# A change to a kernel

A Trainium2 kernel in Tile for eight cores. Each change is traced through the code before it is run; then its result is given, and at the end why.

## The inputs

From the reference program:

~~~python
kernel_name = 'mk_decoder_preln_d1_seqx_r2_84d666'
~~~

The reference program's inputs, by name, type and shape, before any split over the cores:

~~~text
x: bfloat16 [16, 100, 512]
ctx_1024: bfloat16 [16, 722, 512]
L0_attn_WQ: bfloat16 [512, 2048]
L0_attn_bQ: bfloat16 [2048]
L0_attn_WK: bfloat16 [512, 512]
L0_attn_bK: bfloat16 [512]
L0_attn_WV: bfloat16 [512, 2048]
L0_attn_bV: bfloat16 [2048]
L0_attn_WO: bfloat16 [512, 512]
L0_attn_bO: bfloat16 [512]
L0_attn_sink_scalars: bfloat16 [64]
L0_attn_v_nulls: bfloat16 [64, 32]
L0_xattn_Wq: bfloat16 [512, 512]
L0_xattn_bq: bfloat16 [512]
L0_xattn_Wk: bfloat16 [512, 512]
L0_xattn_bk: bfloat16 [512]
L0_xattn_Wv: bfloat16 [512, 512]
L0_xattn_bv: bfloat16 [512]
L0_xattn_Wo: bfloat16 [512, 512]
L0_xattn_bo: bfloat16 [512]
L0_ffn_w_freq_real: bfloat16 [512, 512]
L0_ffn_w_freq_imag: bfloat16 [512, 512]
L0_ffn_bias: bfloat16 [512]
~~~

## The kernel

This version passes the check below.

~~~python
import numpy as np
import ml_dtypes
import concourse.bass as bass
from concourse import mybir
F32 = mybir.dt.float32
BF = mybir.dt.bfloat16
ALU = mybir.AluOpType
ACTF = mybir.ActivationFunctionType
AX = mybir.AxisListType
T = 100
KV = 722
HK = 361
NB = 2
BIG = float(2**40)
NEG = -30000.0
SCALE = float(1.0 / np.sqrt(np.float32(32.0)))
def input_shard_spec():
    ax = ("core_a", "core_b", "hbm")
    return {"x": (ax, None, None), "ctx_1024": (ax, None, None)}
def _tables():
    bf = ml_dtypes.bfloat16
    t = {}
    p = np.arange(128)
    rm = np.zeros((128, 128), np.float32)
    for i in range(64):
        rm[2 * i + 1, 2 * i] = -1.0
        rm[2 * i, 2 * i + 1] = 1.0
    bones = (p[:, None] // 32 == p[None, :] // 32).astype(np.float32)
    d = p % 32
    inv = 1.0 / 10000.0 ** (2.0 * (d // 2) / 32.0)
    ang = np.arange(T)[None, :] * inv[:, None]
    eye = np.eye(128, dtype=np.float32)
    t["pa"] = np.concatenate([eye, -eye, rm, bones, np.cos(ang), np.sin(ang)], 1).astype(np.float32).astype(bf)
    q = np.arange(T)[:, None]
    k = np.arange(T)[None, :]
    dist = q - k
    masks = np.stack([(dist >= g) & (dist < h) for h, g in [(16, 0), (128, 16), (128, 0)]], 0)
    mb = np.where(masks, 0.0, NEG)
    zb = np.where((~masks).any(-1), 0.0, NEG)
    t["pb"] = np.concatenate(
        [
            mb.transpose(1, 0, 2).reshape(T, 300),
            mb.transpose(2, 0, 1).reshape(T, 300),
            (~masks).astype(np.float32).transpose(2, 0, 1).reshape(T, 300),
            np.repeat(zb.T[:, :, None], 16, 2).reshape(T, 48),
        ],
        1,
    ).astype(np.float32).astype(bf)
    sel = np.zeros((33, 10, T), np.float32)
    for r, row in enumerate((0, 1, 2, 3, 4, 32, 5, 6, 7, 8)):
        sel[row, r, :] = 4.0 if r == 3 else 1.0
    t["sel"] = sel.astype(bf)
    ne = np.zeros((33, 48, 101), np.float32)
    for h in range(48):
        ne[h % 16, h, :] = -1.0
    t["negE"] = ne.astype(bf)
    n = np.arange(512)
    w = 2 * np.pi * ((n[:, None] * n[None, :]) % 512) / 512.0
    co, si = np.cos(w), np.sin(w)
    def cut(ms, width):
        a = np.stack([m.reshape(4, 128, 512 // width, width) for m in ms], 0)
        return a.transpose(3, 2, 1, 0, 4).reshape(512 // width, 128, -1).astype(np.float32).astype(bf)
    t["fq"] = cut([co, si, -co], 128)
    t["fm"] = cut([co, si], 256)
    return t
def kernel(tc, ins, outs):
    nc = tc.nc
    out = outs[0]
    dram = {k: nc.inline_tensor(v, name="tb_" + k) for k, v in _tables().items()}
    with (
        tc.sbuf_pool(name="const", bufs=1) as cp,
        tc.sbuf_pool(name="work", bufs=2) as wp,
        tc.sbuf_pool(name="topk", bufs=3) as kp,
        tc.psum_pool(name="ps", bufs=1) as pp,
    ):
        lane = {"mode": 0, "n": 0}
        def b1(shape, dtype=F32, name="b1", tag="bx"):
            if lane["mode"] == 0:
                tag = ("b1", "bx")[lane["n"] % 2]
                lane["n"] += 1
            full = pp.tile([128, 512] if dtype == F32 else [128, 1024], dtype, name=name, tag=tag, bufs=2)
            n = int(np.prod(shape[1:]))
            v = full[0 : shape[0], 0:n]
            if len(shape) == 3:
                v = v.rearrange("p (a b) -> p a b", a=shape[1])
            elif len(shape) == 4:
                v = v.rearrange("p (a b c) -> p a b c", a=shape[1], b=shape[2])
            return v
        def b2(name, tag):
            return pp.tile([128, 2, 512], F32, name=name, tag=tag, bufs=1)
        nc.scalar.preload_act_table_set("natural_log_exp_and_others")
        pid = nc.sync.partition_id()
        x_sb = cp.tile([T, NB, 512], BF, name="x_sb")
        nc.sync.dma_start(out=x_sb[:, 0, :], in_=ins["x"][0])
        def load_const(k, eng):
            a = dram[k]
            tl = cp.tile(list(a.shape), BF, name="c_" + k)
            eng.dma_start(out=tl[:], in_=a[:])
            return tl
        def load_w(name, c0, c1, tag, eng, slot=None):
            tl = cp.tile([128, 4, c1 - c0], BF, name=tag, tag=slot or tag)
            eng.dma_start(out=tl[:], in_=ins[name][:, c0:c1].rearrange("(c p) o -> p c o", p=128))
            return tl
        def tload_w(name, tag):
            tl = cp.tile([128, 4, 512], BF, name=tag)
            nc.sync.dma_start_transpose(out=tl[:], in_=ins[name][:, :])
            return tl
        brow = cp.tile([65, 512], BF, name="brow")
        nc.vector.memset(brow[:], 0.0)
        sel = cp.tile([65, 10, T], BF, name="c_sel")
        nc.vector.memset(sel[32:64], 0.0)
        nc.vector.memset(sel[64:65], 0.0)
        negE = cp.tile([65, 48, 101], BF, name="c_negE")
        nc.vector.memset(negE[32:64], 0.0)
        def brows(r0, name, nr, eng):
            eng.dma_start(out=brow[r0 : r0 + nr, :], in_=ins[name][0 : nr * 512].rearrange("(r o) -> r o", r=nr))
        pa = load_const("pa", nc.sync)
        nc.sync.dma_start(out=sel[0:33], in_=dram["sel"][:])
        brows(8, "L0_attn_bK", 1, nc.sync)
        brows(5, "L0_attn_bQ", 3, nc.sync)
        nc.sync.dma_start(out=x_sb[:, 1, :], in_=ins["x"][1])
        ident, nident, rot, bones = (pa[:, i * 128 : (i + 1) * 128] for i in range(4))
        cosT = pa[:, 512 : 512 + T]
        sinT = pa[:, 512 + T : 512 + 2 * T]
        wk = load_w("L0_attn_WK", 0, 512, "wk", nc.sync)
        wq = [load_w("L0_attn_WQ", 0, 512, "wq0", nc.sync)]
        pb = load_const("pb", nc.sync)
        wv = [load_w("L0_attn_WV", 0, 512, "wv0", nc.sync)]
        nc.sync.dma_start(out=negE[0:32], in_=dram["negE"][0:32])
        nc.sync.dma_start(out=negE[64:65], in_=dram["negE"][32:33])
        for i in (1, 2):
            wq.append(load_w("L0_attn_WQ", i * 512, (i + 1) * 512, f"wq{i}", nc.sync))
            wv.append(load_w("L0_attn_WV", i * 512, (i + 1) * 512, f"wv{i}", nc.sync))
        maskb = pb[:, 0:300].rearrange("p (a k) -> p a k", a=3)
        maskbT = pb[:, 300:600].rearrange("p (a k) -> p a k", a=3)
        nmaskT = pb[:, 600:900].rearrange("p (a k) -> p a k", a=3)
        zb = pb[:, 900:948]
        brows(0, "L0_attn_bV", 3, nc.scalar)
        brows(3, "L0_attn_bO", 1, nc.scalar)
        brows(4, "L0_ffn_bias", 1, nc.scalar)
        rowt = cp.tile([24, 128], BF, name="rowt")
        def rows(r0, name, n0, n1):
            nr = (n1 - n0) // 128
            nc.gpsimd.dma_start(
                out=rowt[r0 : r0 + nr, :], in_=ins[name][n0:n1].rearrange("(r p) -> r p", p=128)
            )
        va = [cp.tile([101, 48, 33], BF, name=f"va{b}") for b in range(NB)]
        nc.gpsimd.memset(va[0][:, :, 32:33], 1.0)
        sinkrow = cp.tile([65, 48], BF, name="sinkrow")
        nc.gpsimd.dma_start(out=sinkrow[64:65, :], in_=ins["L0_attn_sink_scalars"][0:48][None, :])
        sinkb = cp.tile([T, 48], BF, name="sinkb")
        nc.gpsimd.dma_start(out=sinkb[:], in_=ins["L0_attn_sink_scalars"][0:48].partition_broadcast(T))
        kz = [[cp.tile([128, 4, T], BF, name=f"kz{b}{j}") for j in range(4)] for b in range(NB)]
        for j in range(4):
            nc.gpsimd.memset(kz[0][j][:], 0.0)
        nc.gpsimd.dma_start(out=va[0][100:101, :, 0:32], in_=ins["L0_attn_v_nulls"][0:48, :][None, :, :])
        rows(0, "L0_xattn_bq", 0, 512)
        rows(4, "L0_xattn_bk", 0, 512)
        rows(8, "L0_xattn_bv", 0, 512)
        rows(12, "L0_attn_bV", 1536, 2048)
        nc.gpsimd.dma_start(
            out=rowt[16:20, :],
            in_=ins["L0_attn_v_nulls"][48:64, :].rearrange("(r j) d -> r (j d)", j=4),
        )
        nc.gpsimd.dma_start(
            out=rowt[20:24, :].rearrange("r (j d) -> r j d", d=32),
            in_=ins["L0_attn_sink_scalars"][48:64].rearrange("(r j) -> r j", j=4)[:, :, None].to_broadcast([4, 4, 32]),
        )
        ctxT = [cp.tile([128, 4, 736], BF, name=f"ctxT{b}") for b in range(NB)]
        xwkT = tload_w("L0_xattn_Wk", "xwkT")
        nc.sync.dma_start_transpose(out=ctxT[0][:, :, 0:720], in_=ins["ctx_1024"][0][0:720, :])
        xwqT = tload_w("L0_xattn_Wq", "xwqT")
        wv.append(load_w("L0_attn_WV", 1536, 2048, "wv3", nc.sync))
        wo = load_w("L0_attn_WO", 0, 512, "wo", nc.sync)
        xwvT = tload_w("L0_xattn_Wv", "xwvT")
        nc.sync.dma_start_transpose(out=ctxT[1][:, :, 0:720], in_=ins["ctx_1024"][1][0:720, :])
        xwoT = tload_w("L0_xattn_Wo", "xwoT")
        ctail = cp.tile([2, NB, 512], BF, name="ctail")
        nc.gpsimd.dma_start(out=ctail[:], in_=ins["ctx_1024"][:, 720:722, :].rearrange("b k c -> k b c"))
        xbo = cp.tile([33, 512], BF, name="xbo")
        nc.gpsimd.dma_start(out=xbo[32:33, :], in_=ins["L0_xattn_bo"][:][None, :])
        nc.gpsimd.dma_start(out=va[1][100:101, :, 0:32], in_=ins["L0_attn_v_nulls"][0:48, :][None, :, :])
        for j in range(4):
            nc.gpsimd.memset(kz[1][j][:], 0.0)
        nc.gpsimd.memset(va[1][:, :, 32:33], 1.0)
        pcol = cp.tile([128, 24], F32, name="pcol")
        bqs = cp.tile([128, 4], F32, name="bqs")
        zt = cp.tile([T, 48], F32, name="zt")
        c3a = cp.tile([128, 4], F32, name="c3a")
        o3c = cp.tile([128, 4], F32, name="o3c")
        def do_tanh(dst, src, tmp):
            nc.scalar.activation(out=tmp, in_=src, func=ACTF.Exp, scale=2.0)
            nc.vector.tensor_scalar(out=tmp, in0=tmp, scalar1=1.0, scalar2=None, op0=ALU.add)
            nc.vector.reciprocal(tmp, tmp)
            nc.vector.tensor_scalar(out=dst, in0=tmp, scalar1=-2.0, scalar2=1.0, op0=ALU.mult, op1=ALU.add)
        def prep_sinks():
            th1 = cp.tile([T, 48], F32, name="th1")
            do_tanh(zt[:], sinkb[:], th1[:])
            nc.vector.tensor_tensor(out=zt[:], in0=zt[:], in1=zb, op=ALU.max)
            th2 = cp.tile([65, 48], F32, name="th2")
            do_tanh(negE[64:65, :, 100], sinkrow[64:65, :], th2[64:65, :])
        def prep_cols():
            pt = b1([128, 24], BF, "pcol_ps")
            nc.tensor.transpose(pt, rowt[:], ident[0:24, 0:24])
            nc.vector.tensor_copy(out=pcol[:], in_=pt)
            nc.vector.tensor_scalar(out=bqs[:], in0=pcol[:, 0:4], scalar1=SCALE, scalar2=None, op0=ALU.mult)
            ts3 = cp.tile([128, 4], F32, name="ts3")
            th3 = cp.tile([128, 4], F32, name="th3")
            do_tanh(ts3[:], pcol[:, 20:24], th3[:])
            mx3 = cp.tile([128, 4], F32, name="mx3")
            nc.vector.tensor_scalar(out=mx3[:], in0=ts3[:], scalar1=0.0, scalar2=None, op0=ALU.max)
            nc.scalar.activation(out=c3a[:], in_=mx3[:], func=ACTF.Exp, scale=-1.0)
            c3b = cp.tile([128, 4], F32, name="c3b")
            nc.vector.tensor_sub(c3b[:], ts3[:], mx3[:])
            nc.scalar.activation(out=c3b[:], in_=c3b[:], func=ACTF.Exp)
            z3 = cp.tile([128, 4], F32, name="z3")
            nc.vector.scalar_tensor_tensor(out=z3[:], in0=c3a[:], scalar=float(T), in1=c3b[:], op0=ALU.mult, op1=ALU.add)
            nc.vector.reciprocal(z3[:], z3[:])
            nc.vector.tensor_mul(c3a[:], c3a[:], z3[:])
            nc.vector.tensor_mul(c3b[:], c3b[:], z3[:])
            nc.vector.scalar_tensor_tensor(out=o3c[:], in0=pcol[:, 12:16], scalar=float(T), in1=c3a[:], op0=ALU.mult, op1=ALU.mult)
            nc.vector.tensor_mul(c3b[:], c3b[:], pcol[:, 16:20])
            nc.vector.tensor_add(o3c[:], o3c[:], c3b[:])
        def layernorm(src, dst, nm):
            st = wp.tile([T, 6], F32, name="st" + nm, tag="lnst")
            mv = wp.tile([T, 2], F32, name="mv" + nm, tag="lnmv")
            rs = wp.tile([T, 1], F32, name="rs" + nm, tag="lnrs")
            nc.vector.bn_stats(out=st[:], in_=src)
            nc.vector.bn_aggr(out=mv[:], in_=st[:])
            nc.vector.tensor_scalar(out=rs[:], in0=mv[:, 1:2], scalar1=1e-5, scalar2=None, op0=ALU.add)
            nc.scalar.activation(out=rs[:], in_=rs[:], func=ACTF.Ln)
            nc.scalar.activation(out=rs[:], in_=rs[:], func=ACTF.Exp, scale=-0.5)
            nc.vector.tensor_scalar(
                out=dst, in0=src, scalar1=mv[:, 0:1], scalar2=rs[:, 0:1], op0=ALU.subtract, op1=ALU.mult
            )
        def transpose4(src, dst, nm):
            ps = b1([128, 4, T], BF, "tp" + nm)
            for c in range(4):
                nc.tensor.transpose(ps[:, c, :], src[:, c * 128 : (c + 1) * 128], ident[0:T, 0:T])
            nc.vector.tensor_copy(out=dst, in_=ps)
        epsq = cp.tile([128, 1], F32, name="epsq")
        nc.vector.memset(epsq[:], float(np.finfo(np.float32).eps))
        onec = cp.tile([128, 1], BF, name="onec")
        nc.vector.memset(onec[:], 1.0)
        xT = [cp.tile([128, 4, T], BF, name=f"xT{b}") for b in range(NB)]
        qh = [cp.tile([128, 12, T], BF, name=f"qh{b}") for b in range(NB)]
        mxT = [[cp.tile([65, T], BF, name=f"mxT{b}{r}") for r in range(3)] for b in range(NB)]
        for b in range(NB):
            for r in range(3):
                nc.gpsimd.memset(mxT[b][r][:], 0.0)
                nc.gpsimd.memset(mxT[b][r][64:65, :], 1.0)
        x1 = [cp.tile([T, 512], F32, name=f"x1_{b}") for b in range(NB)]
        xs = [cp.tile([128, 4], BF, name=f"xs{b}") for b in range(NB)]
        obs = [[None] * 3 for b in range(NB)]
        def xprep(b):
            xn = wp.tile([T, 512], BF, name="xn", tag="xn")
            layernorm(x_sb[:, b, :], xn[:], f"a{b}")
            transpose4(xn, xT[b][:], f"a{b}")
            ps = b1([128, 4], F32, "xsps")
            for c in range(4):
                nc.tensor.matmul(ps[:, c : c + 1], lhsT=xn[:, c * 128 : (c + 1) * 128], rhs=onec[0:T, :], start=True, stop=True)
            nc.vector.tensor_copy(out=xs[b][:], in_=ps)
            yield
        pend = {}
        def qk_a(b, w, row, un):
            ps = b1([128, 4, T], F32, "qkps")
            for g in range(4):
                for c in range(4):
                    nc.tensor.matmul(
                        ps[:, g, :], lhsT=w[:, c, g * 128 : (g + 1) * 128], rhs=xT[b][:, c, :], start=(c == 0), stop=False
                    )
                nc.tensor.matmul(
                    ps[:, g, :], lhsT=brow[:, g * 128 : (g + 1) * 128], rhs=sel[:, row, :], start=False, stop=True
                )
            a = wp.tile([128, 4, T], BF, name="qka", tag="qka", bufs=3)
            nc.scalar.copy(out=a[:], in_=ps)
            sq = wp.tile([128, 4, T], BF, name="qksq", tag="qksq", bufs=3)
            nc.scalar.activation(out=sq[:], in_=ps, func=ACTF.Square)
            pend[b, un] = (a, sq)
            yield
        def qk_b(b, un):
            a, sq = pend.pop((b, un))
            rt = b1([128, 4, T], F32, "rt")
            nc.tensor.matmul(rt, lhsT=rot, rhs=a[:], start=True, stop=True)
            ss = b1([128, 4, T], F32, "ss")
            nc.tensor.matmul(ss, lhsT=bones, rhs=sq[:], start=True, stop=True)
            rs = wp.tile([128, 4, T], F32, name="qkrs", tag="qkrs", bufs=2)
            if un is None:
                nc.scalar.activation(out=rs[:], in_=ss, func=ACTF.Ln)
            else:
                nc.scalar.activation(out=rs[:], in_=ss, func=ACTF.Ln, scale=1.0 / 32.0, bias=epsq[:, 0:1])
            rsb = wp.tile([128, 4, T], BF, name="qkrsb", tag="qkrsb", bufs=2)
            nc.scalar.activation(out=rsb[:], in_=rs[:], func=ACTF.Exp, scale=-0.5)
            c4 = cosT[:, None, :].to_broadcast([128, 4, T])
            s4 = sinT[:, None, :].to_broadcast([128, 4, T])
            t1 = wp.tile([128, 4, T], BF, name="qkt1", tag="qkt1", bufs=2)
            nc.vector.tensor_tensor(out=t1[:], in0=a[:], in1=c4, op=ALU.mult)
            t2 = wp.tile([128, 4, T], BF, name="qkt2", tag="qkt2", bufs=2)
            nc.vector.tensor_tensor(out=t2[:], in0=rt, in1=s4, op=ALU.mult)
            nc.vector.tensor_tensor(out=t1[:], in0=t1[:], in1=t2[:], op=ALU.add)
            if un is None:
                for j in range(4):
                    sl = slice(32 * j, 32 * j + 32)
                    eng = nc.gpsimd if b else nc.vector
                    eng.tensor_tensor(out=kz[b][j][sl], in0=t1[sl], in1=rsb[sl], op=ALU.mult)
            else:
                nc.vector.tensor_tensor(out=qh[b][:, un : un + 4, :], in0=t1[:], in1=rsb[:], op=ALU.mult)
            yield
        def values(b, br):
            ps = b1([T, 512], F32, "vps")
            for c in range(4):
                nc.tensor.matmul(ps, lhsT=xT[b][:, c, :], rhs=wv[br][:, c, :], start=(c == 0), stop=False)
            nc.tensor.matmul(ps, lhsT=sel[:, br, :], rhs=brow[:], start=False, stop=True)
            nc.scalar.copy(
                out=va[b][0:T, br * 16 : (br + 1) * 16, 0:32], in_=ps.rearrange("p (h d) -> p h d", d=32)
            )
            yield
        o3 = [cp.tile([128, 4], F32, name=f"o3{b}") for b in range(NB)]
        def branch3(b):
            ps = b1([128, 4], F32, "v3ps")
            for g in range(4):
                for c in range(4):
                    nc.tensor.matmul(
                        ps[:, g : g + 1], lhsT=wv[3][:, c, g * 128 : (g + 1) * 128], rhs=xs[b][:, c : c + 1],
                        start=(c == 0), stop=(c == 3),
                    )
            nc.vector.tensor_tensor(out=o3[b][:], in0=ps, in1=c3a[:], op=ALU.mult)
            nc.vector.tensor_tensor(out=o3[b][:], in0=o3[b][:], in1=o3c[:], op=ALU.add)
            yield
        e0s = {}
        def attn_s(b, br, wide):
            mxa = wp.tile([T, 16], F32, name="mxa", tag="mxa", bufs=2)
            step = 2 if wide else 1
            for g0 in range(0, 4, step):
                if wide:
                    full = b2("sps", ("s1", "s2")[g0 // 2])
                    pss = [full[0:T, w, 0 : 4 * T].rearrange("p (j t) -> p j t", j=4) for w in range(2)]
                else:
                    pss = [b1([T, 4, T], F32, "sps")]
                for w, ps in enumerate(pss):
                    g = g0 + w
                    nc.tensor.matmul(
                        ps, lhsT=ident[0:T, 0:T], rhs=maskb[:, br : br + 1, :].to_broadcast([T, 4, T]),
                        start=True, stop=False,
                    )
                    for j in range(4):
                        nc.tensor.matmul(
                            ps[:, j, :], lhsT=qh[b][:, br * 4 + g, :], rhs=kz[b][j][:, g, :], start=False, stop=(j == 3)
                        )
                if wide:
                    nc.vector.tensor_reduce(
                        out=mxa[:, g0 * 4 : g0 * 4 + 8].rearrange("p (w j) -> p w j", w=2),
                        in_=full[0:T, :, 0 : 4 * T].rearrange("p w (j t) -> p w j t", j=4), axis=AX.X, op=ALU.max,
                    )
                else:
                    nc.vector.tensor_reduce(out=mxa[:, g0 * 4 : g0 * 4 + 4], in_=pss[0], axis=AX.X, op=ALU.max)
                yield
            mxb = wp.tile([T, 16], BF, name="mxb", tag="mxb")
            nc.vector.tensor_tensor(out=mxb[:], in0=mxa[:], in1=zt[:, br * 16 : br * 16 + 16], op=ALU.max)
            pst = b1([16, T], BF, "mxtps")
            nc.tensor.transpose(pst, mxb[:], ident[0:T, 0:T])
            nc.vector.tensor_copy(out=mxT[b][br][0:16, :], in_=pst)
            e0 = wp.tile([T, 16], F32, name="e0", tag="e0", bufs=3)
            nc.scalar.activation(out=e0[:], in_=mxb[:], func=ACTF.Exp, scale=-1.0)
            e0s[b, br] = e0
            yield
        def attn_o(b, br):
            e0 = e0s.pop((b, br))
            ob = wp.tile([T, 16, 32], BF, name=f"ob{br}", tag=f"ob{br}", bufs=1)
            obs[b][br] = ob
            pts = []
            def st(g):
                un = br * 4 + g
                ps = b1([101, 4, T], F32, "stps")
                for j in range(4):
                    nc.tensor.matmul(
                        ps[:, j, :], lhsT=negE[:, un * 4 + j, :], rhs=mxT[b][br][:], start=(j == 0), stop=False,
                        skip_group_check=True,
                    )
                nc.tensor.matmul(
                    ps[0:T], lhsT=ident[0:T, 0:T], rhs=maskbT[:, br : br + 1, :].to_broadcast([T, 4, T]),
                    start=False, stop=False, skip_group_check=True,
                )
                for j in range(4):
                    nc.tensor.matmul(
                        ps[0:T, j, :], lhsT=kz[b][j][:, g, :], rhs=qh[b][:, un, :], start=False, stop=(j == 3),
                        skip_group_check=True,
                    )
                pt_ = wp.tile([101, 4, T], BF, name="pT", tag="pT", bufs=4)
                nc.scalar.activation(out=pt_[:], in_=ps, func=ACTF.Exp)
                pts.append(pt_)
            def u(hf):
                h0 = br * 16 + hf * 8
                ups = b1([T, 8, 33], F32, "ups")
                nc.tensor.matmul(ups, lhsT=nmaskT[:, br, :], rhs=va[b][0:T, h0 : h0 + 8, :], start=True, stop=True)
                eu = wp.tile([T, 8, 33], BF, name="eu", tag="eu", bufs=2)
                nc.vector.tensor_tensor(
                    out=eu[:], in0=ups, in1=e0[:, hf * 8 : hf * 8 + 8, None].to_broadcast([T, 8, 33]), op=ALU.mult
                )
                return eu
            def o(hf, eu):
                h0 = br * 16 + hf * 8
                ops = b1([T, 8, 33], F32, "ops")
                nc.tensor.matmul(ops, lhsT=ident[0:T, 0:T], rhs=eu[:], start=True, stop=False)
                for h in range(8):
                    nc.tensor.matmul(
                        ops[:, h, :], lhsT=pts[hf * 2 + h // 4][:, h % 4, :], rhs=va[b][:, h0 + h, :], start=False,
                        stop=(h == 7),
                    )
                rz = wp.tile([T, 8], F32, name="rz", tag="rz")
                nc.vector.reciprocal(rz[:], ops[:, :, 32])
                nc.vector.tensor_tensor(
                    out=ob[:, hf * 8 : hf * 8 + 8, :], in0=ops[:, :, 0:32],
                    in1=rz[:, :, None].to_broadcast([T, 8, 32]), op=ALU.mult,
                )
            eu0 = u(0)
            st(0)
            yield
            st(1)
            yield
            eu1 = u(1)
            st(2)
            yield
            o(0, eu0)
            st(3)
            yield
            o(1, eu1)
            yield
        def attn_end(b):
            ot = b1([128, 4, T], F32, "otps")
            for g in range(4):
                for br in range(3):
                    nc.tensor.matmul(
                        ot[:, g, :], lhsT=obs[b][br][:].rearrange("p h d -> p (h d)")[:, g * 128 : (g + 1) * 128],
                        rhs=ident[0:T, 0:T], start=(br == 0), stop=(br == 2),
                    )
            oT = wp.tile([128, 4, T], BF, name="oT", tag="oT")
            nc.vector.tensor_tensor(
                out=oT[:], in0=ot, in1=o3[b][:, :, None].to_broadcast([128, 4, T]), op=ALU.add
            )
            ps = b1([T, 512], F32, "wops")
            nc.tensor.matmul(ps, lhsT=sel[:, 3, :], rhs=brow[:], start=True, stop=False)
            for c in range(4):
                nc.tensor.matmul(ps, lhsT=oT[:, c, :], rhs=wo[:, c, :], start=False, stop=(c == 3))
            nc.vector.scalar_tensor_tensor(
                out=x1[b][:], in0=ps, scalar=0.25, in1=x_sb[:, b, :], op0=ALU.mult, op1=ALU.add
            )
            yield
        def self_attn(b, wide):
            yield from qk_a(b, wk, 9, None)
            yield from qk_a(b, wq[0], 6, 0)
            yield from qk_b(b, None)
            yield from qk_b(b, 0)
            yield from qk_a(b, wq[1], 7, 4)
            yield from values(b, 0)
            if b == 0:
                prep_sinks()
            yield from attn_s(b, 0, wide)
            yield from qk_b(b, 4)
            yield from attn_s(b, 1, wide)
            yield from qk_a(b, wq[2], 8, 8)
            yield from attn_o(b, 0)
            yield from values(b, 1)
            yield from qk_b(b, 8)
            yield from attn_s(b, 2, wide)
            yield from attn_o(b, 1)
            yield from values(b, 2)
            if b == 0:
                prep_cols()
                ctx_tail(0)
                for g in range(2):
                    ctx_k(0, g, ("s1", "s2")[g % 2])
            yield from branch3(b)
            yield from attn_o(b, 2)
            yield from attn_end(b)
        kT = [cp.tile([128, 4, KV], BF, name=f"kT{b}") for b in range(NB)]
        vx = [cp.tile([128, 6, 512], BF, name=f"vx{b}") for b in range(NB)]
        def ctx_tail(b):
            ps = b1([128, 4, 2], BF, "ctps")
            for c in range(4):
                nc.tensor.transpose(ps[:, c, :], ctail[0:2, b, c * 128 : (c + 1) * 128], ident[0:2, 0:2])
            nc.vector.tensor_copy(out=ctxT[b][:, :, 720:722], in_=ps)
        def ctx_k(b, g, tag):
            if tag is None:
                pss = [b1([128, HK], F32, "kps") for hf in range(2)]
            else:
                full = b2("kps", tag)
                pss = [full[:, hf, 0:HK] for hf in range(2)]
            for hf in range(2):
                for c in range(4):
                    nc.tensor.matmul(
                        pss[hf], lhsT=xwkT[:, c, g * 128 : (g + 1) * 128],
                        rhs=ctxT[b][:, c, hf * HK : (hf + 1) * HK], start=(c == 0), stop=(c == 3),
                    )
                if tag is None:
                    nc.scalar.activation(
                        out=kT[b][:, g, hf * HK : (hf + 1) * HK], in_=pss[hf], func=ACTF.Identity, bias=pcol[:, 4 + g : 5 + g]
                    )
            if tag is not None:
                nc.scalar.activation(
                    out=kT[b][:, g, :].rearrange("p (a k) -> p a k", a=2), in_=full[:, :, 0:HK], func=ACTF.Identity,
                    bias=pcol[:, 4 + g : 5 + g],
                )
        def ctx_v(b, m):
            n = min(128, KV - m * 128)
            ps = b1([n, 512], F32, "xvps")
            for c in range(4):
                nc.tensor.matmul(
                    ps, lhsT=ctxT[b][:, c, m * 128 : m * 128 + n], rhs=xwvT[:, c, :], start=(c == 0), stop=(c == 3)
                )
            nc.scalar.copy(out=vx[b][0:n, m, :], in_=ps)
        qz = [cp.tile([128, 4, 3, 4, 32], BF, name=f"qz{b}") for b in range(NB)]
        qr = cp.tile([128, 8 * 144], BF, name="qr")
        for b in range(NB):
            nc.gpsimd.memset(qz[b][:], 0.0)
        nc.gpsimd.memset(qr[:], 0.0)
        qrv = qr[:].rearrange("p (a n) -> p a n", n=144)
        def xq(b):
            xn = wp.tile([T, 512], BF, name="xn2", tag="xn")
            layernorm(x1[b][:], xn[:], f"b{b}")
            xnT = wp.tile([128, 4, T], BF, name="xnT", tag="xnT")
            transpose4(xn, xnT[:], f"b{b}")
            qt = wp.tile([128, 4, 4], BF, name="qt", tag="qt")
            for g in range(4):
                ps = b1([128, T], F32, "xqps")
                for c in range(4):
                    nc.tensor.matmul(
                        ps, lhsT=xwqT[:, c, g * 128 : (g + 1) * 128], rhs=xnT[:, c, :], start=(c == 0), stop=(c == 3)
                    )
                for j in range(4):
                    sl = slice(32 * j, 32 * j + 32)
                    src = ps[sl, 0:96].rearrange("p (i s) -> p i s", s=32)
                    if j % 2 or b:
                        nc.scalar.activation(
                            out=qz[b][sl, g, :, j, :], in_=src, func=ACTF.Identity, scale=SCALE, bias=bqs[sl, g : g + 1]
                        )
                    else:
                        nc.vector.tensor_scalar(
                            out=qz[b][sl, g, :, j, :], in0=src, scalar1=SCALE, scalar2=bqs[sl, g : g + 1],
                            op0=ALU.mult, op1=ALU.add,
                        )
                nc.vector.tensor_scalar(
                    out=qt[:, g, :], in0=ps[:, 96:100], scalar1=SCALE, scalar2=bqs[:, g : g + 1], op0=ALU.mult, op1=ALU.add
                )
            for j in range(4):
                sl = slice(32 * j, 32 * j + 32)
                nc.gpsimd.tensor_copy(out=qrv[sl, 4 * b : 4 * b + 4, 4 * j : 4 * j + 4], in_=qt[sl])
        es = [cp.tile([128, 768], BF, name=f"es{i}") for i in range(2)]
        for e in es:
            nc.gpsimd.memset(e[:, KV:768], 0.0)
        aoT = [cp.tile([128, 4, T], BF, name=f"aoT{b}") for b in range(NB)]
        cst = cp.tile([128, 2], F32, name="cst")
        nc.vector.memset(cst[:, 0:1], -1.0)
        nc.vector.memset(cst[:, 1:2], BIG)
        H2 = 181
        H3 = HK - H2
        WW = H2 + 24
        vio = cp.tile([128, 25, 3], F32, name="vio")
        def scores(ps, parts, more):
            for hf in range(2):
                for n, (lhs, kt) in enumerate(parts):
                    nc.tensor.matmul(
                        ps[:, hf, 0:HK], lhsT=lhs, rhs=kt[:, hf * HK : (hf + 1) * HK],
                        start=(n == 0), stop=(n == len(parts) - 1 and not more),
                    )
        def st_scores(t):
            s1 = b2("s1", "s1")
            scores(s1, t["parts"], False)
            s = kp.tile([128, 2, HK], F32, name="s", tag="s", bufs=4)
            nc.scalar.copy(out=s[:], in_=s1[:, :, 0:HK])
            t["s"] = s
        def st_fold(t):
            s = t["s"]
            hi = kp.tile([128, HK], F32, name="hi", tag="hi", bufs=2)
            nc.vector.tensor_tensor(out=hi[:], in0=s[:, 0, :], in1=s[:, 1, :], op=ALU.max)
            lo = kp.tile([128, HK], F32, name="lo", tag="lo", bufs=2)
            nc.gpsimd.tensor_tensor(out=lo[:], in0=s[:, 0, :], in1=hi[:], op=ALU.subtract)
            nc.gpsimd.tensor_tensor(out=lo[:], in0=lo[:], in1=s[:, 1, :], op=ALU.add)
            w = kp.tile([128, WW], F32, name="w", tag="w", bufs=3)
            nc.vector.tensor_tensor(out=w[:, 0:H3], in0=hi[:, 0:H3], in1=hi[:, H2:HK], op=ALU.max)
            nc.gpsimd.tensor_copy(out=w[:, H3:H2], in_=hi[:, H3:H2])
            lo2 = kp.tile([128, H3], F32, name="lo2", tag="lo2", bufs=2)
            if t["n"] % 2:
                nc.vector.tensor_tensor(out=lo2[:], in0=hi[:, 0:H3], in1=hi[:, H2:HK], op=ALU.min)
            else:
                nc.gpsimd.tensor_tensor(out=lo2[:], in0=hi[:, 0:H3], in1=w[:, 0:H3], op=ALU.subtract)
                nc.gpsimd.tensor_tensor(out=lo2[:], in0=lo2[:], in1=hi[:, H2:HK], op=ALU.add)
            t["w"], t["lo"], t["lo2"] = w, lo, lo2
        def st_top(t):
            w = t["w"]
            nc.vector.max(out=w[:, H2 : H2 + 8], in_=t["lo"][:])
            nc.vector.max(out=w[:, H2 + 8 : H2 + 16], in_=t["lo2"][:, 0 : H3 // 2])
            nc.vector.max(out=w[:, H2 + 16 : H2 + 24], in_=t["lo2"][:, H3 // 2 : H3])
            m8 = kp.tile([128, 32], F32, name="m8", tag="m8", bufs=2)
            v = kp.tile([128, WW], F32, name="v", tag="v", bufs=1)
            src = w
            for r in range(4):
                nc.vector.max(out=m8[:, 8 * r : 8 * r + 8], in_=src[:])
                if r < 3:
                    nc.vector.match_replace(
                        out=v[:], in_to_replace=m8[:, 8 * r : 8 * r + 8], in_values=src[:], imm_value=-3.0e38
                    )
                    src = v
            nc.gpsimd.tensor_tensor(
                out=vio[:, t["n"], :], in0=w[:, H2 + 7 : WW : 8], in1=m8[:, 31:32].to_broadcast([128, 3]), op=ALU.subtract
            )
            cut_bias(t, m8)
        def st_top_plain(t):
            s = t["s"][:].rearrange("p a k -> p (a k)")
            m8 = kp.tile([128, 32], F32, name="m8", tag="m8", bufs=2)
            v = cp.tile([128, KV], F32, name="vp", tag="wq0")
            src = s
            for r in range(4):
                nc.vector.max(out=m8[:, 8 * r : 8 * r + 8], in_=src)
                if r < 3:
                    nc.vector.match_replace(
                        out=v[:], in_to_replace=m8[:, 8 * r : 8 * r + 8], in_values=src, imm_value=-3.0e38
                    )
                    src = v[:]
            cut_bias(t, m8)
        def cut_bias(t, m8):
            bt = kp.tile([128, 4], F32, name="bt", tag="bt", bufs=4)
            nc.vector.tensor_tensor(out=bt[:, 0:2], in0=m8[:, 0:32:31], in1=cst[:], op=ALU.mult)
            nc.gpsimd.tensor_tensor(out=bt[:, 2:3], in0=bt[:, 0:1], in1=m8[:, 31:32], op=ALU.add)
            nc.gpsimd.tensor_scalar(
                out=bt[:, 3:4], in0=bt[:, 2:3], scalar1=BIG * 2.0**-22, scalar2=bt[:, 1:2], op0=ALU.mult, op1=ALU.add
            )
            t["bt"] = bt
        def st_exp(t):
            bt = t["bt"]
            r_ = kp.tile([128, 2, HK], BF, name="r", tag="r", bufs=2)
            nc.scalar.activation(out=r_[:], in_=t["s"][:], func=ACTF.Relu, scale=-BIG, bias=bt[:, 3:4])
            s2 = b2("s2", "s2")
            scores(s2, t["parts"], True)
            for hf in range(2):
                nc.tensor.matmul(s2[:, hf, 0:HK], lhsT=nident, rhs=r_[:, hf, :], start=False, stop=True)
            e = es[t["n"] % 2]
            z = kp.tile([128, 2], F32, name="z", tag="z", bufs=2)
            nc.scalar.activation(
                out=e[:, 0:KV].rearrange("p (a k) -> p a k", a=2), in_=s2[:, :, 0:HK], func=ACTF.Exp, bias=bt[:, 0:1],
                accum_out=z[:, 0:1],
            )
            nc.vector.reciprocal(z[:, 1:2], z[:, 0:1])
            dg = kp.tile([128, 128], BF, name="dg", tag="dg", bufs=2)
            nc.gpsimd.tensor_scalar(out=dg[:], in0=ident, scalar1=z[:, 1:2], scalar2=1.0, op0=ALU.mult, op1=ALU.mult)
            t["e"], t["dg"] = e, dg
        def st_pv(t):
            e, dg = t["e"], t["dg"]
            pT = kp.tile([128, 6, 128], BF, name="xpT", tag="xpT", bufs=2)
            for hf in range(2):
                ps = b1([128, 3, 128], F32, "ptps", "b1")
                for c in range(3):
                    cc = hf * 3 + c
                    nc.tensor.matmul(ps[:, c, :], lhsT=e[:, cc * 128 : (cc + 1) * 128], rhs=dg[:], start=True, stop=True)
                nc.scalar.copy(out=pT[:, 3 * hf : 3 * hf + 3, :], in_=ps)
            if t["kind"] is not None:
                b, g, i = t["kind"]
                oz = b1([128, 32], F32, "oz", "b1")
                for j in range(4):
                    sl = slice(32 * j, 32 * j + 32)
                    for c in range(6):
                        n = min(128, KV - c * 128)
                        nc.tensor.matmul(
                            oz[sl, :], lhsT=vx[b][0:n, c, (4 * g + j) * 32 : (4 * g + j + 1) * 32], rhs=pT[0:n, c, sl],
                            start=(c == 0), stop=(c == 5),
                        )
                nc.scalar.copy(out=aoT[b][:, g, 32 * i : 32 * i + 32], in_=oz)
                return
            o = b1([128, 8, 16], F32, "or", "b1")
            for a in range(8):
                b, g = a // 4, a % 4
                for c in range(6):
                    n = min(128, KV - c * 128)
                    nc.tensor.matmul(
                        o[:, a, :], lhsT=vx[b][0:n, c, g * 128 : (g + 1) * 128], rhs=pT[0:n, c, a * 16 : (a + 1) * 16],
                        start=(c == 0), stop=(c == 5),
                    )
            for j in range(4):
                sl = slice(32 * j, 32 * j + 32)
                for b in range(NB):
                    (nc.vector.tensor_copy if b else nc.scalar.copy)(
                        out=aoT[b][sl, :, 96:100], in_=o[sl, 4 * b : 4 * b + 4, 4 * j : 4 * j + 4]
                    )
        def ffn_q(part):
            ps = b1([128, 4, 128], F32, "fqps")
            pairs = [(ff["wfr"], 0), (ff["wfi"], 1)] if part == 0 else [(ff["wfr"], 1), (ff["wfi"], 2)]
            for m in range(4):
                n = 0
                for w, f in pairs:
                    for c in range(4):
                        nc.tensor.matmul(
                            ps[:, m, :], lhsT=w[:, c, m * 128 : (m + 1) * 128], rhs=ff["fq"][:, c, f, :],
                            start=(n == 0), stop=(n == 7),
                        )
                        n += 1
                yield
            nc.scalar.copy(out=ff["q"][:, part], in_=ps)
            yield
        def ffn_m():
            ps = b1([128, 256], F32, "fmps")
            n = 0
            for part in range(2):
                for c in range(4):
                    nc.tensor.matmul(
                        ps, lhsT=ff["q"][:, part, c, :], rhs=ff["fm"][:, c, part, :], start=(n == 0), stop=(n == 7)
                    )
                    n += 1
            ml = cp.tile([128, 256], BF, name="ml")
            nc.scalar.mul(out=ml[:], in_=ps, mul=1.0 / 512.0)
            mg = cp.tile([128, 8, 256], BF, name="mg", tag="wv2")
            with tc.collective(replica_groups=[list(range(8))], shared_outs=[mg[:]], sems=1) as cc:
                (recv,) = cc.sems
                cc.remote_dma_broadcast_einops(mg[:], ml[:], remote_sem=recv, repeat="R p f -> S p R f")
                cc.wait_inc(recv, 16, acquire=[mg[:]])
            ff["mf"] = mg[:].rearrange("p (c h) f -> p c (h f)", c=4)
        mine = [cp.tile([T, 512], BF, name=f"mine{b}") for b in range(NB)]
        def bias_row():
            bvc = cp.tile([128, 4], BF, name="bvc")
            nc.vector.tensor_copy(out=bvc[:], in_=pcol[:, 8:12])
            psf = b1([128, 512], F32, "brps")
            ps = psf[32:33, :]
            for c in range(4):
                nc.tensor.matmul(ps, lhsT=bvc[:, c : c + 1], rhs=xwoT[:, c, :], start=(c == 0), stop=(c == 3))
            nc.vector.tensor_tensor(out=brow[32:33, :], in0=ps, in1=xbo[32:33, :], op=ALU.add)
        def tail(b):
            ps = b1([T, 512], F32, "xops")
            nc.tensor.matmul(ps, lhsT=sel[:, 5, :], rhs=brow[:], start=True, stop=False)
            for c in range(4):
                nc.tensor.matmul(ps, lhsT=aoT[b][:, c, :], rhs=xwoT[:, c, :], start=False, stop=(c == 3))
            x2 = wp.tile([T, 512], F32, name="x2", tag="x2", bufs=1)
            nc.vector.tensor_tensor(out=x2[:], in0=ps, in1=x1[b][:], op=ALU.add)
            xn = wp.tile([T, 512], BF, name="xn3", tag="xn")
            layernorm(x2[:], xn[:], f"c{b}")
            xnT = wp.tile([128, 4, T], BF, name="xnT3", tag="xnT")
            transpose4(xn, xnT[:], f"c{b}")
            ps2 = b1([T, 512], F32, "ffps")
            nc.tensor.matmul(ps2, lhsT=sel[:, 4, :], rhs=brow[:], start=True, stop=False)
            for c in range(4):
                nc.tensor.matmul(ps2, lhsT=xnT[:, c, :], rhs=ff["mf"][:, c, :], start=False, stop=(c == 3))
            nc.vector.tensor_tensor(out=mine[b][:], in0=ps2, in1=x2[:], op=ALU.add)
        def gather(b):
            with tc.collective(replica_groups=[list(range(8))], shared_outs=[every[b][:]], sems=1) as cc:
                (recv,) = cc.sems
                cc.remote_dma_broadcast_einops(every[b][:], mine[b][:], remote_sem=recv, repeat="R p f -> S p R f")
                cc.wait_inc(recv, 16, acquire=[every[b][:]])
            nc.sync.dma_start(out=out[:, :, :].rearrange("(r b) t c -> b t r c", b=NB)[b], in_=every[b][:])
        def drain(*gens):
            for g_ in gens:
                for _ in g_:
                    pass
        drain(xprep(0), xprep(1), self_attn(0, True))
        xq(0)
        for g in range(2, 4):
            ctx_k(0, g, ("s1", "s2")[g % 2])
        lane["mode"] = 1
        ff = {}
        def ff_load():
            wfr = load_w("L0_ffn_w_freq_real", 0, 512, "wfr", nc.sync, "wk")
            wfi = load_w("L0_ffn_w_freq_imag", 0, 512, "wfi", nc.sync, "wq0")
            fq = cp.tile([128, 4, 3, 128], BF, name="fq", tag="wq1")
            nc.sync.dma_start(
                out=fq[:].rearrange("p a b c -> p (a b c)"),
                in_=dram["fq"][bass.ds(pid // 2, 1), :, :].rearrange("o p f -> p (o f)"),
            )
            fm = cp.tile([128, 4, 2, 256], BF, name="fm", tag="wq2")
            nc.sync.dma_start(
                out=fm[:].rearrange("p a b c -> p (a b c)"),
                in_=dram["fm"][bass.ds(pid % 2, 1), :, :].rearrange("o p f -> p (o f)"),
            )
            q = cp.tile([128, 2, 4, 128], BF, name="fqq", tag="wv0")
            ff.update(wfr=wfr, wfi=wfi, fq=fq, fm=fm, q=q)
            bias_row()
        def extras():
            for m in range(6):
                ctx_v(0, m)
                yield
            yield from self_attn(1, False)
            ctx_tail(1)
            for g in range(4):
                ctx_k(1, g, None)
                yield
            xq(1)
            yield
            for m in range(6):
                ctx_v(1, m)
                yield
            ff_load()
            yield from ffn_q(0)
            yield from ffn_q(1)
            ffn_m()
            yield
        tiles = [
            dict(kind=(b, g, i), parts=[(qz[b][:, g, i].rearrange("p j s -> p (j s)"), kT[b][:, g])])
            for b in range(NB) for g in range(4) for i in range(3)
        ]
        rest = dict(kind=None, parts=[(qr[:, a * 128 : (a + 1) * 128], kT[a // 4][:, a % 4]) for a in range(8)])
        tiles.insert(16, rest)
        for n, t in enumerate(tiles):
            t["n"] = n
        ex = extras()
        NT = len(tiles)
        for n in range(NT + 4):
            if n < NT:
                st_scores(tiles[n])
            if 0 <= n - 1 < NT:
                st_fold(tiles[n - 1])
            if 0 <= n - 3 < NT:
                st_exp(tiles[n - 3])
            if 0 <= n - 2 < NT:
                st_top(tiles[n - 2])
            if 0 <= n - 4 < NT:
                st_pv(tiles[n - 4])
            for _ in range(7 if n < 12 else 3):
                next(ex, None)
            if n == 19:
                drain(ex)
            if n == 21:
                every = [cp.tile([T, 8, 512], BF, name=f"every{b}", tag=("c_negE", "ctxT0")[b]) for b in range(NB)]
                tail(0)
        vm = cp.tile([128, 1], F32, name="vm")
        nc.vector.tensor_reduce(out=vm[:], in_=vio[:].rearrange("p n c -> p (n c)"), axis=AX.X, op=ALU.max)
        vb = cp.tile([128, 1], BF, name="vb")
        nc.vector.tensor_scalar(out=vb[:], in0=vm[:], scalar1=0.0, scalar2=None, op0=ALU.is_gt)
        vps = b1([1, 1], F32, "vps_")
        nc.tensor.matmul(vps, lhsT=vb[:], rhs=onec[:], start=True, stop=True)
        vi = cp.tile([1, 1], mybir.dt.int32, name="vi")
        nc.vector.tensor_copy(out=vi[:], in_=vps)
        flag = nc.values_load(vi[0:1, 0:1], min_val=0, max_val=128)
        with tc.If(flag > 0):
            for t in tiles:
                st_scores(t)
                st_top_plain(t)
                st_exp(t)
                st_pv(t)
            tail(0)
        gather(0)
        tail(1)
        gather(1)
~~~

## The check

Each version is built for the chip and then run in the instruction-level simulator with its race detector on. The run must end, and the outputs must be finite and agree with the reference within bounds. A version can fail by a data race, a semaphore race, a deadlock, NaN or inf, wrong values, a read of memory that it has not written, or a refusal by the build. The simulator fills memory that was never written with NaN and refuses most reads of bytes that still belong to an earlier tile. Tile gives a tile its slot at its first write; tiles of one tag take their slots in the order in which the code first writes them, while other ready work may be reordered; a deadlock over slots is found when the kernel is built.

## Change 1, to the kernel above

~~~diff
--- before.py
+++ after.py
@@ -50,7 +50,7 @@
     for r, row in enumerate((0, 1, 2, 3, 4, 32, 5, 6, 7, 8)):
         sel[row, r, :] = 4.0 if r == 3 else 1.0
     t["sel"] = sel.astype(bf)
-    ne = np.zeros((33, 48, 101), np.float32)
+    ne = np.zeros((65, 48, 101), np.float32)
     for h in range(48):
         ne[h % 16, h, :] = -1.0
     t["negE"] = ne.astype(bf)
@@ -111,7 +111,6 @@
         nc.vector.memset(sel[32:64], 0.0)
         nc.vector.memset(sel[64:65], 0.0)
         negE = cp.tile([65, 48, 101], BF, name="c_negE")
-        nc.vector.memset(negE[32:64], 0.0)
         def brows(r0, name, nr, eng):
             eng.dma_start(out=brow[r0 : r0 + nr, :], in_=ins[name][0 : nr * 512].rearrange("(r o) -> r o", r=nr))
         pa = load_const("pa", nc.sync)
@@ -126,8 +125,7 @@
         wq = [load_w("L0_attn_WQ", 0, 512, "wq0", nc.sync)]
         pb = load_const("pb", nc.sync)
         wv = [load_w("L0_attn_WV", 0, 512, "wv0", nc.sync)]
-        nc.sync.dma_start(out=negE[0:32], in_=dram["negE"][0:32])
-        nc.sync.dma_start(out=negE[64:65], in_=dram["negE"][32:33])
+        nc.sync.dma_start(out=negE[:], in_=dram["negE"][:])
         for i in (1, 2):
             wq.append(load_w("L0_attn_WQ", i * 512, (i + 1) * 512, f"wq{i}", nc.sync))
             wv.append(load_w("L0_attn_WV", i * 512, (i + 1) * 512, f"wv{i}", nc.sync))
@@ -272,7 +270,7 @@
                 nc.tensor.matmul(
                     ps[:, g, :], lhsT=brow[:, g * 128 : (g + 1) * 128], rhs=sel[:, row, :], start=False, stop=True
                 )
-            a = wp.tile([128, 4, T], BF, name="qka", tag="qka", bufs=3)
+            a = wp.tile([128, 4, T], BF, name="qka", tag="qka", bufs=4)
             nc.scalar.copy(out=a[:], in_=ps)
             sq = wp.tile([128, 4, T], BF, name="qksq", tag="qksq", bufs=3)
             nc.scalar.activation(out=sq[:], in_=ps, func=ACTF.Square)
@@ -301,7 +299,7 @@
             if un is None:
                 for j in range(4):
                     sl = slice(32 * j, 32 * j + 32)
-                    eng = nc.gpsimd if b else nc.vector
+                    eng = nc.vector
                     eng.tensor_tensor(out=kz[b][j][sl], in0=t1[sl], in1=rsb[sl], op=ALU.mult)
             else:
                 nc.vector.tensor_tensor(out=qh[b][:, un : un + 4, :], in0=t1[:], in1=rsb[:], op=ALU.mult)
@@ -360,13 +358,13 @@
             pst = b1([16, T], BF, "mxtps")
             nc.tensor.transpose(pst, mxb[:], ident[0:T, 0:T])
             nc.vector.tensor_copy(out=mxT[b][br][0:16, :], in_=pst)
-            e0 = wp.tile([T, 16], F32, name="e0", tag="e0", bufs=3)
+            e0 = wp.tile([T, 16], F32, name="e0", tag="e0", bufs=4)
             nc.scalar.activation(out=e0[:], in_=mxb[:], func=ACTF.Exp, scale=-1.0)
             e0s[b, br] = e0
             yield
         def attn_o(b, br):
             e0 = e0s.pop((b, br))
-            ob = wp.tile([T, 16, 32], BF, name=f"ob{br}", tag=f"ob{br}", bufs=1)
+            ob = wp.tile([T, 16, 32], BF, name=f"ob{br}", tag=f"ob{br}", bufs=2)
             obs[b][br] = ob
             pts = []
             def st(g):
@@ -386,14 +384,14 @@
                         ps[0:T, j, :], lhsT=kz[b][j][:, g, :], rhs=qh[b][:, un, :], start=False, stop=(j == 3),
                         skip_group_check=True,
                     )
-                pt_ = wp.tile([101, 4, T], BF, name="pT", tag="pT", bufs=4)
+                pt_ = wp.tile([101, 4, T], BF, name="pT", tag="pT", bufs=5)
                 nc.scalar.activation(out=pt_[:], in_=ps, func=ACTF.Exp)
                 pts.append(pt_)
             def u(hf):
                 h0 = br * 16 + hf * 8
                 ups = b1([T, 8, 33], F32, "ups")
                 nc.tensor.matmul(ups, lhsT=nmaskT[:, br, :], rhs=va[b][0:T, h0 : h0 + 8, :], start=True, stop=True)
-                eu = wp.tile([T, 8, 33], BF, name="eu", tag="eu", bufs=2)
+                eu = wp.tile([T, 8, 33], BF, name="eu", tag="eu", bufs=3)
                 nc.vector.tensor_tensor(
                     out=eu[:], in0=ups, in1=e0[:, hf * 8 : hf * 8 + 8, None].to_broadcast([T, 8, 33]), op=ALU.mult
                 )
@@ -457,24 +455,21 @@
                 prep_sinks()
             yield from attn_s(b, 0, wide)
             yield from qk_b(b, 4)
+            yield from qk_a(b, wq[2], 8, 8)
             yield from attn_s(b, 1, wide)
-            yield from qk_a(b, wq[2], 8, 8)
             yield from attn_o(b, 0)
+            yield from qk_b(b, 8)
             yield from values(b, 1)
-            yield from qk_b(b, 8)
             yield from attn_s(b, 2, wide)
             yield from attn_o(b, 1)
             yield from values(b, 2)
             if b == 0:
                 prep_cols()
-                ctx_tail(0)
-                for g in range(2):
-                    ctx_k(0, g, ("s1", "s2")[g % 2])
             yield from branch3(b)
             yield from attn_o(b, 2)
             yield from attn_end(b)
         kT = [cp.tile([128, 4, KV], BF, name=f"kT{b}") for b in range(NB)]
-        vx = [cp.tile([128, 6, 512], BF, name=f"vx{b}") for b in range(NB)]
+        vx = [[cp.tile([128, 3, 512], BF, name="vx0", tag=f"vx0{h}") for h in range(2)], None]
         def ctx_tail(b):
             ps = b1([128, 4, 2], BF, "ctps")
             for c in range(4):
@@ -503,12 +498,14 @@
                 )
         def ctx_v(b, m):
             n = min(128, KV - m * 128)
+            if vx[b] is None:
+                vx[b] = [cp.tile([128, 3, 512], BF, name="vx1", tag=("wv1", "wv3")[h]) for h in range(2)]
             ps = b1([n, 512], F32, "xvps")
             for c in range(4):
                 nc.tensor.matmul(
                     ps, lhsT=ctxT[b][:, c, m * 128 : m * 128 + n], rhs=xwvT[:, c, :], start=(c == 0), stop=(c == 3)
                 )
-            nc.scalar.copy(out=vx[b][0:n, m, :], in_=ps)
+            nc.scalar.copy(out=vx[b][m // 3][0:n, m % 3, :], in_=ps)
         qz = [cp.tile([128, 4, 3, 4, 32], BF, name=f"qz{b}") for b in range(NB)]
         qr = cp.tile([128, 8 * 144], BF, name="qr")
         for b in range(NB):
@@ -661,7 +658,7 @@
                     for c in range(6):
                         n = min(128, KV - c * 128)
                         nc.tensor.matmul(
-                            oz[sl, :], lhsT=vx[b][0:n, c, (4 * g + j) * 32 : (4 * g + j + 1) * 32], rhs=pT[0:n, c, sl],
+                            oz[sl, :], lhsT=vx[b][c // 3][0:n, c % 3, (4 * g + j) * 32 : (4 * g + j + 1) * 32], rhs=pT[0:n, c, sl],
                             start=(c == 0), stop=(c == 5),
                         )
                 nc.scalar.copy(out=aoT[b][:, g, 32 * i : 32 * i + 32], in_=oz)
@@ -672,7 +669,7 @@
                 for c in range(6):
                     n = min(128, KV - c * 128)
                     nc.tensor.matmul(
-                        o[:, a, :], lhsT=vx[b][0:n, c, g * 128 : (g + 1) * 128], rhs=pT[0:n, c, a * 16 : (a + 1) * 16],
+                        o[:, a, :], lhsT=vx[b][c // 3][0:n, c % 3, g * 128 : (g + 1) * 128], rhs=pT[0:n, c, a * 16 : (a + 1) * 16],
                         start=(c == 0), stop=(c == 5),
                     )
             for j in range(4):
@@ -748,11 +745,26 @@
             for g_ in gens:
                 for _ in g_:
                     pass
-        drain(xprep(0), xprep(1), self_attn(0, True))
+        def weave(a, b, lag):
+            for _ in range(lag):
+                next(a, None)
+            done = object()
+            live = [a, b]
+            while live:
+                live = [g_ for g_ in live if next(g_, done) is not done]
+        def ctx(b):
+            ctx_tail(b)
+            for g in range(4):
+                ctx_k(b, g, None)
+                yield
+            for m in range(6):
+                ctx_v(b, m)
+                yield
+        drain(xprep(0), xprep(1))
+        weave(self_attn(0, True), self_attn(1, True), 4)
+        lane["mode"] = 1
+        drain(ctx(0))
         xq(0)
-        for g in range(2, 4):
-            ctx_k(0, g, ("s1", "s2")[g % 2])
-        lane["mode"] = 1
         ff = {}
         def ff_load():
             wfr = load_w("L0_ffn_w_freq_real", 0, 512, "wfr", nc.sync, "wk")
@@ -771,19 +783,9 @@
             ff.update(wfr=wfr, wfi=wfi, fq=fq, fm=fm, q=q)
             bias_row()
         def extras():
-            for m in range(6):
-                ctx_v(0, m)
-                yield
-            yield from self_attn(1, False)
-            ctx_tail(1)
-            for g in range(4):
-                ctx_k(1, g, None)
-                yield
             xq(1)
             yield
-            for m in range(6):
-                ctx_v(1, m)
-                yield
+            yield from ctx(1)
             ff_load()
             yield from ffn_q(0)
             yield from ffn_q(1)
@@ -794,7 +796,7 @@
             for b in range(NB) for g in range(4) for i in range(3)
         ]
         rest = dict(kind=None, parts=[(qr[:, a * 128 : (a + 1) * 128], kT[a // 4][:, a % 4]) for a in range(8)])
-        tiles.insert(16, rest)
+        tiles.insert(15, rest)
         for n, t in enumerate(tiles):
             t["n"] = n
         ex = extras()
@@ -810,7 +812,7 @@
                 st_top(tiles[n - 2])
             if 0 <= n - 4 < NT:
                 st_pv(tiles[n - 4])
-            for _ in range(7 if n < 12 else 3):
+            for _ in range(2):
                 next(ex, None)
             if n == 19:
                 drain(ex)
~~~

### Trace

1. Hunks in order.
   - `ne` grows from 33 to 65 rows. The memset of `negE[32:64]` goes, and two DMAs become one over all 65 rows.
   - `qka` goes to bufs 4, `e0` to 4, `ob{br}` to 2, `pT` to 5, `eu` to 3.
   - The `kz` multiply is always on `nc.vector`.
   - `qk_a(b, wq[2], 8, 8)` and `qk_b(b, 8)` move earlier, and `ctx_tail`/`ctx_k` leave `self_attn`.
   - `vx[0]` becomes two tiles, tags `vx00` and `vx01`. `vx[1]` is made late under `wv1` and `wv3`, and readers index `[c // 3][.., c % 3, ..]`.
   - `weave` interleaves both batches with lag 4, both wide. `ctx(0)` and `xq(0)` follow in lane mode 1.
   - `extras` shrinks, `rest` moves to index 15, and the main loop pulls 2 steps per trip.

2. negE bytes. The old contents were rows 0-31 from the table, rows 32-63 zero, row 64 from table row 32. That table row was zero because `ne[h % 16, h, :]` touches only rows 0-15. The new table has rows 16-64 zero, and `out=negE[:]` of [65,48,101] matches it. `do_tanh(negE[64:65, :, 100], ...)` is still written later in the code, a tracked overwrite. Rows 32-63 are therefore written before the matmul `lhsT=negE[:, un * 4 + j, :]` reads them. `sel` keeps its own 33-row table.

3. Space. Per partition, added: `qka` 800, `e0` 64, `ob` 3×1024 = 3072, `pT` 800, `eu` 528, together 5264. Removed: two `vx` of 6144 become one 6144 in halves, so 6144 goes. The total, before padding, shrinks by 880 bytes. A half is 3×512×2 = 3072, under the 4096 of `wv1` and `wv3`.

4. Step numbers of `self_attn`, one per yield: 1 qk_a K, 2 qk_a 0, 3 qk_b K, 4 qk_b 0, 5 qk_a 4, 6 values 0, 7-9 attn_s 0, 10 qk_b 4, 11 qk_a 8, 12-14 attn_s 1, 15-19 attn_o 0, 20 qk_b 8, 21 values 1, 22-24 attn_s 2, 25-29 attn_o 1, 30 values 2, 31 branch3, 32-36 attn_o 2, 37 attn_end. After the lag, each round runs a(s+4) and then b(s). In `weave`, `next(g_, done)` yields None until the end, so neither generator loses a step.

5. Do `qka` and `qksq` overflow? Pending pairs: a5 gives 1, b1 gives 2, b2 gives 3, b3 leaves 2, b4 leaves 1, b5 makes 2, a10 leaves 1, a11 makes 2, b10 leaves 1, b11 makes 2, a20 and b20 empty it. The peak is 3. `qksq` keeps bufs 3 and is exactly full.
   Under strict rotation, the sixth square (b5) would want the slot of the third (a5), read only at a10, one round later. At b5, though, the squares of b1 and b2 have been consumed by b3 and b4, so two slots are free. A slot is given at the first write from the free ones, so b5 proceeds.

6. `pT`, bufs 5. Within one attn_o the live count runs 1, 2, 3, then o(0) frees two and st(3) adds one, then o(1) empties it. Batches overlap at a19/b15, where a's o(1) precedes b's st(0): count 1. The other overlap: b25 1, b26 2, b27 3, a32 4, b28 down to 2 then 3, a33 4, b29 2, a34 3, a35 2, a36 0, b32 1. The peak is 4.

7. `eu`, bufs 3. b25 and b27 hold two, and a32 makes three. b28 frees one and b29 another, before a34 takes its second. The count reaches exactly 3, and no write needs a fourth slot.

8. `e0`, bufs 4, and `mxa`, bufs 2. `e0` lives from the end of attn_s to u(1): a0 spans a9-a17, b0 a13-a21, a1 a14-a27, b1 a18-a31, a2 a24-a34, b2 from a28. At most three coexist. `mxa`: b's branch 0 spans a11-a13 and a's branch 1 a12-a14, so two; b's branch 1 begins at a16. Both fit. `ob{br}` needs one per batch, and there are two.

9. PSUM. In mode 0 every `b1` tile is written and last read inside one step, so interleaving leaves no tile held across a yield. `s1` and `s2` have one slot each, and each wide step ends with its `tensor_reduce` before yielding. Live tiles in code order never exceed the slots, which leaves no cycle. Banks: 2+2 for `b1`/`bx` and 2+2 for `s1`/`s2`, eight in all.

10. Values moved in time. `prep_sinks` runs at the start of a7, in the round of b3; b first reads `zt` at b9. `prep_cols` runs at a31, before b31 and before every `pcol` use in `ctx_k`. `qk_b(b, 8)` at step 20 precedes `attn_s(b, 2)` at 22, which reads `qh[b][:, 8:12]`. `attn_s(1)` uses `qh` 4-7, written at step 10. `kz` on vector takes `t1[sl]` and `rsb[sl]` from the same start partition, so the two-quadrant hang in the Trainium skill's VectorE page does not arise.

11. `ctx(0)` in mode 1: `ctx_k(b, g, None)` makes two `bx` tiles, and `bx` has two slots. Both are evacuated before the next g. `ctx_tail` writes columns 720:722 first. `wv3` and `wv1` were last read by branch3(1) and values(1,1), all inside `weave`, so `vx[1]` at ctx_v(1,0) takes freed slots. `fqq` (wv0), `mg` (wv2) and `fm` (wq2) likewise come after their former readers.

12. Main loop. At n=0, xq(1) and ctx_k(1,0) run; n=1 does g 1 and 2; n=2 does g 3 and v0; n=5 does v5 and then ff_load. Eleven yields remain for the ffn part, ending about n=10, well before the `drain(ex)` at 19. Batch 1 tiles begin at n=12, with `kT[1]` and `qz[1]` written. `rest` at 15 has `qr` from both xq calls. The first `vx[1]` read is st_pv of tile 12 at n=16. `rest` reaches st_pv at n=19, so `tail(0)` at 21 has all of `aoT[0]` and `ff["mf"]`. `vio[:, t["n"], :]` still covers 25 indices.

13. Halves of `vx`: chunk m goes to `[m // 3][.., m % 3]`, and readers use the same split. Chunk 5 has n = 722-640 = 82 rows written and 82 read. The `tc.If` branch reads the same tiles, and no later tile takes `wv1` or `wv3`. `every[0]` takes `c_negE` (8192 of 9696 bytes) after batch 1 has finished with `negE`.

14. Weighing. No fault found. The riskiest access is the reuse of `wv1`/`wv3` for `vx[1]`, closed by `weave(self_attn(0, True), self_attn(1, True), 4)` finishing every `wv` read before `extras`. The tightest count is `qksq` at three of three, where a builder that rotated slots could stall. The forecast is a pass.

Verdict before the run: it passes the check (chance of passing: 86 in 100).

### Result

The version passed the check.

## Why change 1 passed

A near version deadlocked:

~~~text
concourse.bass_interp.DeadlockException: Deadlock detected!
Tile mg_2534 (needed by I-2536, InstRemoteDMABroadcastHostgenTriggerAnt from kernel.py::706) is waiting for a slot of tag 'wv2' of pool 'const' (bufs=1); all of that tag's slots are held by wv2_138.
Tile ob0_825 (needed by I-916, InstTensorTensor from kernel.py::410) is waiting for a slot of tag 'ob0' (without tag= or offset=, a tile's tag is its name) of pool 'work' (bufs=1); all of that tag's slots are held by ob0_685.
Tile rt_961 (needed by I-962, InstMatmult from kernel.py::282) is waiting for a slot of tag 'b1' of pool 'ps' (bufs=2); all of that tag's slots are held by ops_904, ops_941.
[cut]
~~~

From that version to this one (the hunks that bear on the fault; 9 others are left out):

~~~diff
--- before.py
+++ after.py
@@ -365,5 +365,5 @@
         def attn_o(b, br):
             e0 = e0s.pop((b, br))
-            ob = wp.tile([T, 16, 32], BF, name=f"ob{br}", tag=f"ob{br}", bufs=1)
+            ob = wp.tile([T, 16, 32], BF, name=f"ob{br}", tag=f"ob{br}", bufs=2)
             obs[b][br] = ob
             pts = []
~~~

The place most likely to break is slot lifetime once `weave` interleaves the batches, above all that of `ob{br}`. Its tiles are written in `attn_o` and read last in `attn_end`, by `lhsT=obs[b][br][:]`. With lag 4, batch 0 writes `ob0` at its step 18 and reads it at step 37. Batch 1 first writes its own at its step 18, in the round of batch 0's step 22, fifteen steps before that read. Two such tiles must coexist for `br` 0, and likewise for `br` 1, which batch 1 first writes at its step 28, in the round of batch 0's step 32; `tag=f"ob{br}", bufs=2` supplies them. For `br` 2 one would do, since batch 1 first writes it at its step 35, two rounds after batch 0's step 37.

The near version had `bufs=1`. Its message says that `ob0_825`, needed by `I-916`, an `InstTensorTensor`, waits while `ob0_685` holds the only slot. That instruction is likely batch 1's `out=ob[:, hf * 8 : hf * 8 + 8, :]`. Its input `ops` then cannot be released. `ops_904` and `ops_941` hold both `b1` slots, and `rt_961` waits for one, so work that leads to `attn_end(0)` is likely stopped behind the PSUM tiles whose release needs it. `mg_2534` waiting for `wv2_138` is likely a consequence.

The deciding rule, one slot per tile until its last access, here a read, fits the message and the stated slot rule. The kernel before the change also had `bufs=1`, but there batch 1's `self_attn` began only after `attn_end(0)` had been emitted.

On a chip. No chip run of this version is shown, and a pass in the simulator leaves that open.

The trace in hindsight. The forecast was right. Step 8 decided it in one clause, "`ob{br}` needs one per batch, and there are two", without the span from step 18 to step 37 that makes two necessary. The clause asks too much for `ob2`, whose two tiles never coexist in code order.

Step 6 leaves one meeting unnamed before "The other overlap": batch 0's step 29 shares a round with batch 1's step 25. Its `o(1)` comes first, so the counts given there and the peak of 4 are right.

Step 14 is false in "The tightest count is `qksq` at three of three": `eu` is also three of three by step 7, and `ob0` and `ob1` are two of two. Its named riskiest access, the `wv1`/`wv3` reuse, is not the one the near run exposes.

The worry that rotated slots "could stall" was a guess about the builder. The pass settles it for this build: `qksq` with three slots does not deadlock.

To carry over. When two generators that ran in turn are interleaved, find for each tile of a work tag the last access in code order, and check that `bufs` covers every tile of the tag first written before that access and not yet past its own last access, especially a tile kept until a closing step such as `attn_end`.
